# A change to a kernel

A Trainium2 kernel in Tile. Each change is traced through the code before it is run; then its result is given, and at the end why.

## The inputs

The reference program's inputs, by name, type and shape:

~~~text
L0_attn_u: float32 [4, 1024, 128]
L0_attn_A_log: float32 [128, 16]
L0_attn_W_x: float32 [96, 128]
L0_attn_W_dt: float32 [128, 64]
L0_attn_b_dt: float32 [128]
L0_attn_D_param: float32 [128]
L0_ffn_w_router: float32 [8, 128]
L0_ffn_w_up: float32 [8, 512, 128]
L0_ffn_b_up: float32 [8, 512]
L0_ffn_w_down: float32 [8, 128, 512]
L0_ffn_b_down: float32 [8, 128]
L1_attn_w_lin: float32 [496, 128]
L1_ffn_Wqkv: float32 [6, 128, 3072]
L1_ffn_q_scale: float32 [6, 64]
L1_ffn_k_scale: float32 [6, 64]
L1_ffn_Wo: float32 [6, 1024, 128]
L1_ffn_ln_g: float32 [6, 128]
L1_ffn_ln_b: float32 [6, 128]
L1_ffn_W1: float32 [6, 128, 682]
L1_ffn_b1: float32 [6, 682]
L1_ffn_W2: float32 [6, 341, 128]
L1_ffn_b2: float32 [6, 128]
~~~

## The kernel

This version passes the check below. Parts that the changes do not touch are left out, as marked.

~~~python
from contextlib import ExitStack
import numpy as np
import concourse.bass as bass
import concourse.tile as tile
from concourse import mybir
from concourse.masks import make_identity
from concourse._compat import with_exitstack
F32 = mybir.dt.float32
BF16 = mybir.dt.bfloat16
I32 = mybir.dt.int32
AF = mybir.ActivationFunctionType
ALU = mybir.AluOpType
AX = mybir.AxisListType
PSUM = bass.MemoryType.PSUM
P = 128
NB, SEQ, D = 4, 1024, 128
TPB = SEQ // P
BLK = 512
BPB = SEQ // BLK
STATE, RANK = 16, 64
NEXP, UP = 8, 512
SUB = 256
MAXT = 2 * TPB + NEXP - 1
NUC = UP // P
CH, CK, CR = 16, 31, 8
PADL = CK - 1
DEPTH, HEADS, DH, WIN = 6, 16, 64, 32
PRE = 3 * WIN
COLS = PRE + SEQ + 2 * WIN + 2
NBLK = NB * BPB
INNER = HEADS * DH
# ... lines 32 to 45 left out
class Late:
    space = PSUM
    def __init__(self, bank, make=lambda ap: ap):
        self.bank, self.make = bank, make
    def then(self, f):
        return Late(self.bank, lambda ap: f(self.make(ap)))
    def __getitem__(self, key):
        return self.then(lambda ap: ap[key])
    def rearrange(self, *a, **k):
        return self.then(lambda ap: ap.rearrange(*a, **k))
    def to_broadcast(self, shape):
        return self.then(lambda ap: ap.to_broadcast(shape))
    def model(self):
        return self.make(self.bank.like)
    @property
    def shape(self):
        return self.model().shape
# ... lines 63 to 81 stand in the diff
        n *= k
    return n
def extent(ap, flat):
# ... lines 85 to 91 left out
    for st, n in dims[1:]:
        if st:
            part, have = bits, 1
            while have < n:
                more = min(have, n - have)
# ... lines 97 to 103 left out
        out |= bits << (st * k)
    return out
class Order:
# ... lines 107 to 120 stand in the diff
        out = kw.get("out", args[0] if args else None)
        ins = [a for a in list(args) + list(kw.values()) if a is not out]
        ins = [a.ap if isinstance(a, bass.IndirectOffsetOnAxis) else a for a in ins]
        ins = [a for a in ins if isinstance(a, (Late, bass.AP))]
        if op == "matmul" and kw.get("start") is False:
            ins = ins + [out]
# ... lines 127 to 132 stand in the diff
        u.calls.append((op, args, kw))
        first = len(u.calls) == 1
        if self.forced is None:
# ... lines 136 to 138 left out
        elif first:
            u.cost, u.lag = self.forced, self.LAG[engine]
        func = next((a for a in args if isinstance(a, AF)), None)
        if func is not None:
            u.table = self.TABLE.get(str(func).split(".")[-1])
        if engine == "vector":
            u.both = not any(self.in_psum(a) for a in ins + [out]) and (
                len([a for a in ins if free_size(a) > 1]) > 1
            )
        for a in ins:
# ... lines 149 to 155 stand in the diff
    def touch(self, u, a, write):
        if isinstance(a, Late):
            b = a.bank
            if not b.writes:
                u.banks.append(b)
# ... lines 161 to 188 left out
        if v is not u and v.index not in u.before:
            u.before[v.index] = v
            v.after.append((u, read))
    def length(self, engine, op, out, ins, kw):
# ... lines 193 to 210 left out
        if op == "indirect_dma_start":
            side = kw["out"] if kw["out_offset"] is None else kw["in_"]
# ... lines 213 to 215 left out
        wide = [v for v in views if any(st == 0 for st, _ in list(v.ap)[1:])]
        return 0.18 + n * (1.7e-3 if wide or op == "tensor_scalar" else 2.12e-3), 0.08
    def arrange(self):
        units = self.units
        for u in units:
            u.left = len(u.before)
# ... lines 222 to 236 stand in the diff
                for u in line:
                    if u.index >= oldest + self.AHEAD:
                        continue
# ... lines 240 to 246 stand in the diff
                        t = max(t, clock["gpsimd"])
                    elif e == "gpsimd":
                        t = max(t, locked)
                    if u.table and u.table != table:
                        t += 1.28
                    found.append((t, u))
                if not found:
                    continue
                limit = min(t for t, _ in found) + self.NEAR[e]
                t, u = min((f for f in found if f[0] <= limit), key=lambda f: f[1].index)
# ... lines 257 to 263 stand in the diff
            if u.table:
                table = u.table
            clock[e] = t + u.cost
            if u.both:
                locked = clock[e]
            u.end = clock[e] + u.lag
            if e == "sync":
# ... lines 271 to 276 stand in the diff
            result.append((t, u))
# ... lines 278 to 283 stand in the diff
                if v.engine != e:
                    v.ready = max(v.ready, (u.end if read else clock[e]) + 0.08)
                elif read and e != "tensor":
                    v.ready = max(v.ready, u.end + 0.03)
                v.left -= 1
                if not v.left:
                    ready[v.engine].append(v)
        self.units = [u for _, u in result]
        self.times = [t for t, _ in result]
        return max(u.end for u in self.units)
# ... lines 294 to 301 left out
class Taker:
    def __init__(self, order, engine):
        self.order, self.engine = order, engine
    def __getattr__(self, op):
        return lambda *args, **kw: self.order.take(self.engine, op, args, kw)
class Together:
    def __init__(self, order, cost):
        self.order, self.cost = order, cost
# ... lines 310 to 315 stand in the diff
        self.order.open = self.order.forced = None
class Rings:
    def __init__(self, ctx, tc):
        self.pool = ctx.enter_context(tc.tile_pool(name="sb", bufs=1))
        self.held, self.turn = {}, {}
    def tile(self, shape, dt, name, tag=None, bufs=1):
        tag = tag or name
        n = int(np.prod(shape[1:]))
        ring = self.held.setdefault(tag, [])
        if len(ring) < bufs:
            ring.append(self.pool.tile([P, n], dt, tag=f"{tag}_{len(ring)}", name=f"{tag}_{len(ring)}"))
        k = self.turn[tag] = self.turn.get(tag, -1) + 1
        flat = ring[k % len(ring)][: shape[0], :n]
        if len(shape) == 2:
            return flat
        names = "abcd"[: len(shape) - 1]
        sizes = dict(zip(names[1:], shape[2:]))
        return flat.rearrange(f"p ({' '.join(names)}) -> p {' '.join(names)}", **sizes)
@with_exitstack
# ... lines 335 to 345 stand in the diff
        c.nc.give()
MAMBA, CONV = 60.0, 59.0
ALL, CHOSEN = 66.0, 145.0
def merge(jobs):
    done = [0.0] * len(jobs)
    live = list(range(len(jobs)))
    while live:
        k = min(live, key=lambda k: done[k] / jobs[k][1])
        cost = next(jobs[k][0], None)
        if cost is None:
            live.remove(k)
        else:
            done[k] += cost
class Common:
    def __init__(self, ctx, tc, io, out):
        self.io = io
        psum = ctx.enter_context(tc.tile_pool(name="q", bufs=1, space=PSUM))
        banks = [psum.tile([P, 512], F32, name=f"bank{k}") for k in range(7)]
        self.nc = nc = Order(tc.nc, banks)
        self.dma = dma = nc.sync.dma_start
        self.uin = io["u"].rearrange("b (t p) d -> p b t d", p=P)
        self.uout = out.rearrange("b (t p) d -> p b t d", p=P)
        self.sb = const = Rings(ctx, tc)
        dram = ctx.enter_context(tc.tile_pool(name="dram", bufs=1, space=bass.MemoryType.DRAM))
        self.dram = dram
        self.kept = [dram.tile([P, 4, D], F32, name=f"kept{k}") for k in range(NBLK)]
        self.rows = [dram.tile([PADL + SEQ, D], F32, name=f"rows{b}") for b in range(NB)]
# ... lines 373 to 379 left out
        self.x, self.hs = {}, {}
# ... lines 381 to 386 left out
        self.a_neg = const.tile([P, STATE], F32, name="a_neg")
        dma(out=self.wx, in_=io["W_xT"][:, :RANK])
# ... lines 389 to 424 left out
        for rows in self.rows:
# ... lines 426 to 430 left out
        for listed in self.listed:
            dma(
                out=listed.rearrange("(i p) d -> p i d", p=P),
                in_=zero[:, None, :].to_broadcast([P, MAXT, D]),
            )
    def load(self, k):
        b, j = divmod(k, BPB)
# ... lines 438 to 444 stand in the diff
    def inverse_root(self, dst, v, y):
        nc = self.nc
        e = self.sb.tile(list(v.shape), F32, "ne", tag=f"ne{v.shape[1]}", bufs=4)
        nc.vector.tensor_scalar(y.bitcast(I32), v.bitcast(I32), -0.5, MAGIC, ALU.mult, ALU.add)
        for k in range(3):
            nc.vector.tensor_tensor(out=e, in0=y, in1=v, op=ALU.mult)
            nc.vector.scalar_tensor_tensor(e, e, -0.5, y, ALU.mult, ALU.mult)
            nc.vector.scalar_tensor_tensor(dst if k == 2 else y, e, 1.5, y, ALU.add, ALU.mult)
    def layernorm(self, dst, src, n):
        nc = self.nc
        sb = self.sb
        st = sb.tile([P, n, 6], F32, "st", bufs=5)
        mean = sb.tile([P, n], F32, "mean", bufs=6)
        rs = sb.tile([P, n], F32, "rs", bufs=6)
        w = self.tiny()
        mv = w[:, : 2 * n].rearrange("p (g k) -> p g k", k=2)
        for g in range(n):
            nc.vector.bn_stats(out=st[:, g, :], in_=src[:, g, :])
            nc.vector.bn_aggr(out=mv[:, g, :], in_=st[:, g, :])
# ... lines 464 to 480 stand in the diff
                    dst[:, g, :],
                    src[:, g, :],
                    AF.Identity,
                    bias=mean[:, g : g + 1],
                    scale=rs[:, g : g + 1],
                )
    def transpose4(self, name, pieces):
        ps = self.bank(name)
        v = ps.rearrange("p (g f) -> p g f", g=4)
        with self.nc.together(0.11 * len(pieces)):
            for g, piece in enumerate(pieces):
                p, m = piece.shape
                self.nc.tensor.transpose(v[:m, g, :p], piece, self.ident[:p, :p])
        return v
    def norm(self, x, name, tag):
        xn = self.sb.tile([P, 4, D], F32, f"{name}_xn", tag=tag)
        self.layernorm(xn, x, 4)
        return xn
    def turned(self, xn, name):
# ... lines 500 to 520 stand in the diff
        pr = self.bank("pr")
        nc.tensor.matmul(pr[:RANK, :], self.wx, uT, start=True, stop=True)
        nc.scalar.copy(dtr, pr[:RANK, :])
        pb = self.bank("pb")
        nc.tensor.matmul(
            pb, self.wbc.rearrange("p k n -> p (k n)"), uT, start=True, stop=True
# ... lines 527 to 536 left out
        nc.scalar.activation(ex, pz, AF.Abs, bias=self.bdt)
        nc.scalar.activation(ex, ex, AF.Exp, scale=-1.0)
# ... lines 539 to 544 left out
        nc.gpsimd.tensor_tensor(out=dt, in0=dt, in1=y, op=ALU.add)
        nc.gpsimd.tensor_tensor(out=dtu, in0=dt, in1=uT, op=ALU.mult)
        yield 6
        def spread(n, name):
            ps = self.bank(name)
            nc.tensor.matmul(
                ps, self.sel[:, n : n + 1].to_broadcast([P, P]), parts, start=True, stop=True
# ... lines 552 to 566 stand in the diff
            nc.vector.tensor_tensor(
                out=hc, in0=spread(STATE + n, "csel"), in1=h, op=ALU.mult
            )
            if n:
                nc.gpsimd.tensor_tensor(out=y, in0=y, in1=hc, op=ALU.add)
            yield 2.5
# ... lines 573 to 579 stand in the diff
    def route(self, ks):
        nc = self.nc
        n = 4 * len(ks)
        full, row = [P, n, NEXP], [P, n]
        def tile(name, shape):
            flat = self.sb.tile([P, 8 * int(np.prod(shape[1:])) // n], F32, name, tag="e" + name)
            flat = flat[:, : int(np.prod(shape[1:]))]
            if len(shape) == 2:
                return flat
            return flat.rearrange("p (a b) -> p a b", b=shape[2])
        xn = self.sb.tile([P, 8, D], F32, "exn")
        lg = tile("lg", full)
        for i, k in enumerate(ks):
            part = xn[:, 4 * i : 4 * i + 4, :]
            self.layernorm(part, self.x[k], 4)
            yield 4
            xT = self.sb.tile([P, BLK], F32, "eT")
# ... lines 597 to 630 left out
        for i, dst in enumerate((gates, lg)):
# ... lines 632 to 637 left out
    def biases(self, i, gT, gates):
        nc = self.nc
        ps = self.transpose4("gTp", [gates[:, 4 * i + g, :] for g in range(4)])
# ... lines 641 to 643 left out
        with nc.together(0.9):
            for g in range(4):
                nc.tensor.matmul(
                    pa[:, g, :], gT[:NEXP, g * P : (g + 1) * P], self.bdn, start=True, stop=True
                )
        self.biased = pa
    def all_experts(self, k):
# ... lines 651 to 660 stand in the diff
        def up(sub, w):
            hg = []
            for i in range(NUC // 2):
                pu = self.bank("pu").rearrange("p (u f) -> p u f", u=2)
                h = self.sb.tile([P, 2, SUB], F32, "ehg", bufs=4)
                with nc.together(0.88):
# ... lines 667 to 680 left out
        def down(e, sub, w, hg):
            ts = slice(2 * sub, 2 * sub + 2)
            pd = self.bank("pdn")[:, : 2 * D].rearrange("p (g f) -> p g f", g=2)
            with nc.together(1.85):
                for g in range(2):
                    for uc in range(NUC):
                        nc.tensor.matmul(
                            pd[:, g, :],
                            hg[uc // 2][:, uc % 2, g * P : (g + 1) * P],
                            w[:, UP + uc * D : UP + (uc + 1) * D],
# ... lines 691 to 697 stand in the diff
            nc.gpsimd.tensor_tensor(out=acc[:, ts, :], in0=acc[:, ts, :], in1=ye, op=ALU.add)
            yield 1.5
        last = None
        for i in range(2 * NEXP):
            e, sub = divmod(i, 2)
            if sub == 0:
                w = ahead.pop(0)
            for cost, hg in up(sub, w):
                yield cost
            if i == 0:
                yield from self.biases(0, xn[:, :4, :].rearrange("p g f -> p (g f)"), gates)
                nc.scalar.copy(acc, self.biased)
# ... lines 710 to 717 stand in the diff
        self.layernorm(yn, acc, 4)
        nc.gpsimd.tensor_tensor(out=x, in0=x, in1=yn, op=ALU.add)
        yield 4
    def chosen_experts(self, ks):
        nc, dma = self.nc, self.dma
        n = 4 * len(ks)
        nt = 2 * n + NEXP - 1
# ... lines 725 to 727 left out
        def tile(name, shape, dt=F32):
            return self.sb.tile(shape, dt, name, tag="e" + name)
        def at(idx):
            return bass.IndirectOffsetOnAxis(ap=idx, axis=0)
        yield from self.route(ks)
        xn, _, lg, hot, gates, wgt = self.routed
# ... lines 734 to 738 left out
        with nc.together(1.2):
# ... lines 740 to 751 left out
            for t in range(n):
                nc.tensor.matmul(
                    count[:, w : w + NEXP],
                    self.ones,
                    flat[:, t * NEXP : (t + 1) * NEXP],
                    start=t == 0,
                    stop=t == n - 1,
# ... lines 759 to 765 stand in the diff
            in0=count[:, w : w + NEXP][:, :, None].to_broadcast(square),
            in1=self.steps[:, None, :NEXP].to_broadcast(square),
            op=ALU.is_gt,
        )
        nc.vector.tensor_reduce(out=tiles, in_=more, op=ALU.add, axis=AX.X)
        nc.vector.tensor_tensor_scan(ends, self.one8, tiles, 0.0, ALU.mult, ALU.add)
        nc.vector.tensor_tensor(out=starts, in0=ends, in1=tiles, op=ALU.subtract)
        nc.vector.scalar_tensor_tensor(
            lg, starts[:, None, :].to_broadcast(full), float(P), before, ALU.mult, ALU.add
        )
        places = tile("places", [P, 2, n])
        idx = tile("idx", [P, 2, n], I32)
        for i in range(2):
# ... lines 779 to 786 stand in the diff
            in0=self.steps[:, NEXP : NEXP + nt][:, :, None].to_broadcast(wide),
            in1=ends[:, None, : NEXP - 1].to_broadcast(wide),
            op=ALU.is_ge,
        )
        nc.vector.tensor_reduce(out=whose, in_=past, op=ALU.add, axis=AX.X)
        nc.vector.tensor_scalar(
            widx, whose, float(P), self.steps[:, NEXP + MAXT :], ALU.mult, ALU.add
        )
        yield 3
        for t in range(n):
            for i in range(2):
                nc.gpsimd.indirect_dma_start(
                    out=listed[:, :],
                    out_offset=at(idx[:, i, t : t + 1]),
                    in_=xn[:, t, :],
                    in_offset=None,
# ... lines 803 to 809 stand in the diff
            xs = self.sb.tile([P, D], F32, "exs", bufs=2)
            dma(out=xs, in_=listed[i * P : (i + 1) * P, :])
            return w, xs
        def down(i, w, hg):
            pd = self.bank("pdn")[:, :D]
            with nc.together(0.92):
                for u in range(NUC):
                    nc.tensor.matmul(
                        pd,
                        hg[:, u, :],
                        w[:, UP + u * D : UP + (u + 1) * D],
# ... lines 821 to 830 stand in the diff
            px = self.bank("pxs")[:, :P]
            nc.tensor.transpose(px, xs, self.ident)
            xT = self.sb.tile([P, P], F32, "exsT", bufs=2)
            nc.scalar.copy(xT, px)
            yield 1
            pu = self.bank("pu").rearrange("p (u f) -> p u f", u=NUC)
            with nc.together(0.92):
# ... lines 838 to 841 left out
            hg = self.sb.tile([P, NUC, P], F32, "ehg", bufs=4)
            for u in range(NUC):
                nc.scalar.activation(
                    hg[:, u, :], pu[:, u, :], AF.Gelu, bias=w[:, 2 * UP + u : 2 * UP + u + 1]
                )
            yield 2
# ... lines 848 to 855 stand in the diff
        for i, k in enumerate(ks):
            yield from self.biases(i, self.sb.tile([P, BLK], F32, "eT"), gates)
            acc = self.biased
# ... lines 859 to 865 stand in the diff
                    nc.vector.scalar_tensor_tensor(
                        acc[:, g, :], yk, wgt[:, j, t : t + 1], acc[:, g, :], ALU.mult, ALU.add
                    )
            yn = xn[:, :4, :]
            self.layernorm(yn, acc, 4)
            nc.gpsimd.tensor_tensor(out=self.x[k], in0=self.x[k], in1=yn, op=ALU.add)
            yield 5
    def conv(self, k):
        nc, dma = self.nc, self.dma
# ... lines 875 to 880 stand in the diff
        dma(out=rows[r0 : r0 + BLK, :].rearrange("(g p) d -> p g d", p=P), in_=xn)
        yield 4
        xT = self.sb.tile([P, BLK], F32, "cxT")
# ... lines 884 to 894 stand in the diff
                    in_=bass.AP(first.tensor, first.offset, [[D, P], [1, (k1 - k0) * D]]),
                )
                near.append(piece)
            pw = self.bank("pw")
            nc.tensor.matmul(
                pw[:, : CH * CK], xT[:, g * P : (g + 1) * P], self.wl, start=True, stop=True
# ... lines 901 to 930 left out
            for k0, k1 in ((0, 8), (8, CK - half)):
                nc.gpsimd.tensor_tensor(
# ... lines 933 to 935 left out
                    op=ALU.add,
                )
            nc.vector.tensor_reduce(
# ... lines 939 to 961 stand in the diff
        (slice(0, half), h[:half, PRE + c0 : PRE + c0 + n]),
        (slice(half, P), h[half:, PRE + c0 + 1 : PRE + c0 + 1 + n]),
    ]
class Transformer:
    def __init__(self, ctx, c):
        self.c, self.nc, self.io = c, c.nc, c.io
        one = self.sb = c.sb
        self.mask = one.tile([P, 2, 64], BF16, name="mask")
        self.identb = one.tile([P, P], BF16, name="identb")
        self.lng = one.tile([P, DEPTH], F32, name="lng")
        self.lnb = one.tile([P, DEPTH], F32, name="lnb")
        self.b1 = one.tile([P, 2, 3, DEPTH], F32, name="b1")
        self.b2 = one.tile([P, DEPTH], F32, name="b2")
        self.maskf = one.tile([P, 2, 64], F32, name="maskf", tag="exsT", bufs=2)
        self.wvod = [c.dram.tile([P, 2, 8, D], F32, name=f"wvod{l}") for l in range(DEPTH)]
        self.rotd = [c.dram.tile([P, TPB, 4, DH], F32, name=f"rotd{l}") for l in range(DEPTH)]
        self.w, self.rot = {}, {}
    def prepare(self):
        nc, dma, io, c = self.nc, self.c.dma, self.io, self.c
# ... lines 981 to 985 left out
        ):
            dma(out=t, in_=io[k])
        nc.gpsimd.tensor_copy(self.mask, self.maskf)
        nc.gpsimd.tensor_copy(self.identb, c.ident)
        for g in range(2):
# ... lines 991 to 1037 stand in the diff
            w = self.sb.tile([P, INNER], F32, f"wqk{s}")
            self.c.dma(out=w, in_=self.io["Wqkv"][l, :, s * INNER : (s + 1) * INNER])
            self.w["qk", s] = w
    def load_rot(self, i, l, t):
        rot = self.sb.tile([P, 4, DH], F32, "rot", bufs=3)
        self.c.dma(out=rot, in_=self.rotd[l][:, t])
        self.rot[i] = rot
    def load_vo(self, l):
        w = self.sb.tile([P, 2, INNER // P, D], F32, "wvo")
        self.c.dma(out=w, in_=self.wvod[l])
        self.w["vo"] = w
    def load_ffn(self, l):
        dma, io = self.c.dma, self.io
        w1 = self.sb.tile([P, 2 * DI], F32, "w1")
        w2 = self.sb.tile([P, 3, D], F32, "w2")
        dma(out=w1, in_=io["W1"][l])
        dma(out=w2[:, :2, :], in_=io["W2"][l, : 2 * P].rearrange("(k p) d -> p k d", p=P))
        dma(out=w2[: DI - 2 * P, 2, :], in_=io["W2"][l, 2 * P :])
        self.w["ffn"] = w1, w2
    def project(self, i, b, t):
        nc, c = self.nc, self.c
        lhs = c.hs[b][0][:, PRE + t * P : PRE + (t + 1) * P]
        full, half = [P, HEADS, DH], [P, HEADS // 2, DH]
        rs = []
        rot = self.rot.pop(i)
        w = c.tiny()
        ss = w[:, :32]
        for s in range(2):
            r = self.sb.tile(full, F32, "r", tag=f"r{s}", bufs=2)
            rb = self.sb.tile(full, F32, "rb", bufs=2)
            for j in range(2):
                hd = slice(8 * j, 8 * j + 8)
                ps = c.bank("qk")
                nc.tensor.matmul(
# ... lines 1072 to 1078 stand in the diff
                    out=r[:, hd, :], in0=pv, in1=cos.to_broadcast(half), op=ALU.mult
                )
                nc.vector.tensor_tensor(
                    out=rb[:, hd, :].rearrange("p h (k d) -> p h k d", k=2),
                    in0=swapped(ps),
                    in1=sin.rearrange("p (k d) -> p k d", k=2)[:, None].to_broadcast(
# ... lines 1085 to 1110 left out
    def turn(self, rs, kT):
# ... lines 1112 to 1122 left out
    def scores(self, t, qT, kT):
# ... lines 1124 to 1126 left out
        with nc.together(2.0):
# ... lines 1128 to 1131 left out
            for a in range(8):
                for g in range(4):
                    for e in range(2):
                        rows = slice(e * 64, (e + 1) * 64)
# ... lines 1136 to 1145 left out
        at = self.sb.tile([P, 8, 2, 2 * WIN], F32, "at", bufs=2)
# ... lines 1147 to 1162 left out
        return at
    def windows(self, b, t, chunks):
        nc, c = self.nc, self.c
        px = c.bank("px").rearrange("p (g f) -> p g f", f=P)
        with nc.together(0.11 * len(chunks)):
# ... lines 1168 to 1174 stand in the diff
    def mix(self, b, t, at, before):
        nc, c = self.nc, self.c
        xw = self.windows(b, t, range(4))
        if before is None:
            before = self.windows(b, t, (-2, -1))
        aT = self.sb.tile([P, 8, P], F32, "aT", bufs=2)
        for j in range(2):
            pt = c.bank("aTp").rearrange("p (a f) -> p a f", f=P)
            with nc.together(0.45):
                for a in range(4):
                    nc.tensor.transpose(
                        pt[:, a, :], at[:, 4 * j + a].rearrange("p e k -> p (e k)"), c.ident
                    )
            nc.scalar.copy(aT[:, 4 * j : 4 * j + 4, :], pt)
        yield xw
        zT = self.sb.tile([P, 2, 4, 8, WIN], F32, "zT")
        for j in range(2):
            pz = [c.bank("z").rearrange("p (g a q) -> p g a q", g=2, a=8) for e in range(2)]
            with nc.together(0.97):
                for i in range(2):
                    g = 2 * j + i
                    for e in range(2):
                        rows = slice(e * 64, (e + 1) * 64)
# ... lines 1198 to 1210 left out
        py = c.bank("py")
# ... lines 1212 to 1222 left out
        for (rows, src), (_, dst) in zip(halves(h0, t * P, P), halves(h1, t * P, P)):
# ... lines 1224 to 1230 left out
        ps = c.transpose4("fT", [h1[:, c0 + g * P : c0 + (g + 1) * P] for g in range(4)])
        xn = self.sb.tile([P, 4, D], F32, "fxn")
# ... lines 1233 to 1258 left out
        py = c.bank("fy")
        for k, (u0, m) in enumerate(DI_CHUNKS):
            nc.tensor.matmul(py, w2[:m, k, :], prods[k][:m], start=k == 0, stop=k == 2)
        for (rows, src), (_, dst) in zip(halves(h1, j * BLK, BLK), halves(h0, j * BLK, BLK)):
# ... lines 1263 to 1265 left out
    def output(self, b, j):
        nc, c = self.nc, self.c
        h0 = c.hs[b][0]
        half = P // 2
        ps = [c.bank("t_b")[:, : 4 * half].rearrange("p (g f) -> p g f", g=4) for e in range(2)]
# ... lines 1271 to 1274 left out
        yn = self.sb.tile([P, 4, D], F32, "t_yn", tag="fxn")
# ... lines 1276 to 1279 left out
        c.dma(out=xs, in_=c.kept[b * BPB + j])
        nc.gpsimd.tensor_tensor(out=yn, in0=yn, in1=xs, op=ALU.add)
        c.dma(out=c.uout[:, b, 4 * j : 4 * j + 4, :], in_=yn)
    def run(self):
        c = self.c
        tiles = [(b, l, t) for b in range(NB) for l in range(DEPTH) for t in range(TPB)]
        per = DEPTH * TPB
        projected = {}
        def table(i):
# ... lines 1289 to 1291 left out
        def ahead(i):
            table(i + 1)
            if i < len(tiles):
                b, l, t = tiles[i]
                if i == 0:
                    self.load_qk(0)
                projected[i] = self.project(i, b, t)
# ... lines 1299 to 1313 stand in the diff
        self.load_vo(0)
        self.load_ffn(0)
        kT = self.keys(None)
        at = xw = None
        coming = going = None
        for i in range(len(tiles) + 4):
# ... lines 1320 to 1325 left out
            if 0 < i <= len(tiles):
                bm, lm, tm = tiles[i - 1]
                mixing = self.mix(bm, tm, at, xw if tm else None)
                xw = next(mixing)
# ... lines 1330 to 1333 left out
            if i < len(tiles):
                at = self.scores(t, qT, kT)
# ... lines 1336 to 1363 left out
class Line:
    def __init__(self, jobs, share):
        self.jobs, self.share = list(jobs), share
        self.steps, self.done = None, 0.0
    def time(self, t):
        whole = int(t)
        k = whole % 4
        upto = sum(self.share[:k]) + self.share[k] * (t - whole)
        return (whole - k) + upto * 4 / sum(self.share)
    def advance(self, i, part):
        while self.jobs:
            (stage, total), k, first, last = self.jobs[0]
            now = i + part
            if now <= first:
                return
            if self.steps is None:
                self.steps, self.done = stage(k), 0.0
            a, z = self.time(first), self.time(last)
            due = total * (self.time(now) - a) / (z - a)
            while now >= last or self.done < due:
                cost = next(self.steps, None)
                if cost is None:
                    self.jobs.pop(0)
                    self.steps = None
                    break
                self.done += cost
            else:
                return
def rotary():
    f = np.float32
    half = np.arange(0, DH, 2, dtype=f)
# ... lines 1395 to 1400 left out
    rows = []
# ... lines 1402 to 1410 left out
    first = ok & ((np.arange(P)[:, None] >= WIN) | (j >= WIN))
    return np.where(np.stack([first, ok], 1), np.float32(0.0), np.float32(-BIG)).astype(np.float32)
def steps():
    rows = np.concatenate([np.arange(NEXP) * P, np.arange(MAXT)])
    rows = np.broadcast_to(rows, (P, NEXP + MAXT))
# ... lines 1416 to 1461 left out
    given = layouts({k: np.asarray(v) for k, v in inputs.items()})
    arrays = {f"in_{k}": a for k, a in given.items()}
    io = {
        k: nc.dram_tensor(f"in_{k}", a.shape, mybir.dt.from_np(a.dtype), kind="ExternalInput").ap()
        for k, a in given.items()
    }
# ... lines 1468 to 1472 left out
~~~

## The check

Each version is built for the chip and then run in the instruction-level simulator with its race detector on. The run must end, and the outputs must be finite and agree with the reference within bounds. A version can fail by a data race, a semaphore race, a deadlock, NaN or inf, wrong values, a read of memory that it has not written, or a refusal by the build. The simulator fills memory that was never written with NaN and refuses most reads of bytes that still belong to an earlier tile. Tile gives a tile its slot at its first write; tiles of one tag take their slots in the order in which the code first writes them, while other ready work may be reordered; a deadlock over slots is found when the kernel is built.

## Change 1, to the kernel above

~~~diff
--- before.py
+++ after.py
@@ -63,19 +63,20 @@
     def real(self):
         return self.make(self.bank.ap)
 class Bank:
-    def __init__(self, like):
+    def __init__(self, like, name):
+        self.name = name
         self.like, self.ap, self.left, self.writes, self.reads = like, None, 0, [], []
 class Unit:
     __slots__ = (
         "engine", "calls", "cost", "lag", "before", "after", "banks", "uses", "left", "ready",
-        "end", "index", "table", "both", "given",
+        "end", "index", "table", "both", "given", "side",
     )
     def __init__(self, engine, index):
         self.engine, self.index = engine, index
         self.calls, self.cost, self.lag = [], 0.0, 0.0
         self.before, self.after, self.banks, self.uses = {}, [], [], []
         self.left, self.ready, self.end = 0, 0.0, 0.0
-        self.table, self.both, self.given = None, False, False
+        self.table, self.both, self.given, self.side = None, False, False, False
 def free_size(ap):
     n = 1
     for _, k in list(ap.ap)[1:]:
@@ -107,14 +108,15 @@
     AHEAD = 500
     LAG = {"tensor": 0.20, "vector": 0.10, "scalar": 0.12, "gpsimd": 0.08, "sync": 0.0}
     NEAR = {"tensor": 0.05, "vector": 0.05, "scalar": 0.25, "gpsimd": 0.40, "sync": 1.0}
+    MOST = {"qk": 3}
     TABLE = {"Exp": "exp", "Gelu": "gelu", "Ln": "ln"}
     def __init__(self, nc, banks):
         self.nc, self.free = nc, [(0.0, k) for k in range(len(banks))]
         self.psum, self.units, self.seen, self.open = banks, [], {}, None
         for name in self.LAG:
             setattr(self, name, Taker(self, name))
-    def bank(self):
-        return Late(Bank(self.psum[0]))
+    def bank(self, name):
+        return Late(Bank(self.psum[0], name))
     def together(self, cost):
         return Together(self, cost)
     def take(self, engine, op, args, kw):
@@ -127,6 +129,7 @@
         u = self.open
         if u is None or u.engine != engine:
             u = Unit(engine, len(self.units))
+            u.side = self.side
             self.units.append(u)
             if self.open is not None:
                 raise ValueError("another engine in a unit")
@@ -149,7 +152,7 @@
             self.touch(u, a, False)
         self.touch(u, out, True)
         return u
-    forced = None
+    forced, side = None, False
     @staticmethod
     def in_psum(a):
         return isinstance(a, Late) or a.space == PSUM
@@ -222,15 +225,20 @@
         clock = {e: 0.0 for e in self.LAG}
         ready = {e: [u for u in units if u.engine == e and not u.left] for e in self.LAG}
         pipe, table, locked = 0.0, None, 0.0
-        oldest, needy, k_needy = 0, [u for u in units if u.banks], 0
+        oldest, needy = 0, [[u for u in units if u.banks and u.side == k] for k in (False, True)]
+        for line in needy:
+            line.reverse()
         free = list(self.free)
+        held, stuck = {}, False
         result = []
         while len(result) < len(units):
-            while units[oldest].given:
+            while oldest + 1 < len(units) and (units[oldest].given or units[oldest].side):
                 oldest += 1
-            while k_needy < len(needy) and needy[k_needy].given:
-                k_needy += 1
-            eldest = needy[k_needy] if k_needy < len(needy) else None
+            for line in needy:
+                while line and line[-1].given:
+                    line.pop()
+            eldest = [line[-1] for line in needy if line]
+            first = min(eldest, key=lambda u: u.index, default=None)
             best = None
             for e, line in ready.items():
                 found = []
@@ -240,7 +248,10 @@
                     t = max(clock[e], u.ready)
                     if u.banks:
                         n = len(u.banks)
-                        if len(free) < n or (u is not eldest and len(free) < n + 2):
+                        if len(free) < n + (0 if u is first or stuck else 1 if u in eldest else 2):
+                            continue
+                        name = u.banks[0].name
+                        if held.get(name, 0) >= self.MOST.get(name, 9):
                             continue
                         t = max(t, free[n - 1][0])
                     if u.both:
@@ -257,7 +268,11 @@
                 if best is None or t < best[0]:
                     best = t, u
             if best is None:
-                raise ValueError("no unit can be given out")
+                if stuck:
+                    raise ValueError("no unit can be given out")
+                stuck = True
+                continue
+            stuck = False
             t, u = best
             e = u.engine
             ready[e].remove(u)
@@ -271,6 +286,7 @@
                 pipe = max(pipe, t) + (u.lag - 2.0)
                 u.end = pipe + 2.0
             for b in u.banks:
+                held[b.name] = held.get(b.name, 0) + 1
                 b.ap = self.psum[free.pop(0)[1]]
                 b.slot = next(k for k, p in enumerate(self.psum) if p is b.ap)
             u.given = True
@@ -278,6 +294,7 @@
             for b in u.uses:
                 b.left -= 1
                 if not b.left:
+                    held[b.name] -= 1
                     free.append((u.end + 0.08, b.slot))
                     free.sort()
             for v, read in u.after:
@@ -310,6 +327,7 @@
     def __enter__(self):
         o = self.order
         o.open = Unit("tensor", len(o.units))
+        o.open.side = o.side
         o.units.append(o.open)
         o.forced = self.cost
     def __exit__(self, *_):
@@ -335,11 +353,9 @@
 def sandwich(ctx: ExitStack, tc: tile.TileContext, io: dict, out: bass.AP):
     c = Common(ctx, tc, io, out)
     t = Transformer(ctx, c)
-    prepare = t.prepare()
-    for _ in c.mamba(0):
-        next(prepare, None)
-    merge([(c.mamba(1), MAMBA), (c.all_experts(0), ALL), (prepare, 2.0 * DEPTH)])
-    merge([(c.conv(0), CONV), (c.all_experts(1), ALL)])
+    merge([(c.mamba(0), MAMBA), (t.prepare(), 4.0)])
+    merge([(c.mamba(1), MAMBA), (c.all_experts(0), ALL)])
+    merge([(c.conv(0), CONV), (c.all_experts(1), ALL), (c.mamba(2), MAMBA)])
     t.run()
     c.nc.arrange()
     with tc.manual_schedule():
@@ -438,7 +454,7 @@
         self.x[k] = self.sb.tile([P, 4, D], F32, "x", bufs=4)
         self.dma(out=self.x[k], in_=self.uin[:, b, 4 * j : 4 * j + 4, :])
     def bank(self, name):
-        return self.nc.bank()
+        return self.nc.bank(name)
     def tiny(self):
         self.word += 1
         return self.words[:, self.word % 8, :]
@@ -464,17 +480,8 @@
         nc.vector.tensor_scalar(rs, mv[:, :, 1], EPS, None, ALU.add)
         self.inverse_root(rs, rs, w[:, 32 : 32 + n])
         if src.space == PSUM:
-            nc.vector.tensor_copy(mean, mv[:, :, 0])
-            for g in range(n):
-                nc.vector.tensor_scalar(
-                    dst[:, g, :],
-                    src[:, g, :],
-                    mean[:, g : g + 1],
-                    rs[:, g : g + 1],
-                    ALU.subtract,
-                    ALU.mult,
-                )
-        else:
+            pass
+        if True:
             nc.vector.scalar_tensor_tensor(mean, mv[:, :, 0], -1.0, rs, ALU.mult, ALU.mult)
             for g in range(n):
                 nc.scalar.activation(
@@ -500,21 +507,29 @@
         ps = self.transpose4(f"{name}_T", [xn[:, g, :] for g in range(4)])
         return ps.rearrange("p g f -> p (g f)")
     def big(self):
-        return self.sb.tile([P, 4 * BLK], F32, "near", bufs=3)
+        return self.sb.tile([P, 4 * BLK], F32, "near", bufs=2)
     def mamba(self, k):
         nc = self.nc
         j = k % BPB
         if k not in self.x:
             self.load(k)
         x = self.x[k]
-        big = [self.big() for _ in range(3)]
-        uT, dt, y, dtu = [big[0][:, i * BLK : (i + 1) * BLK] for i in range(4)]
-        ex, w, spare = [big[1][:, i * BLK : (i + 1) * BLK] for i in range(3)]
-        parts = big[1][:, 3 * BLK :].bitcast(BF16)[:, :BLK]
-        abs_, hs = [[big[2][:, (2 * i + e) * BLK : (2 * i + e + 1) * BLK] for e in range(2)] for i in range(2)]
-        hcs = [spare, self.sb.tile([P, BLK], F32, "cxT")]
+        if k == 1:
+            pieces = [
+                self.sb.tile([P, 2, BLK], F32, f"r{i % 2}", bufs=2)[:, e, :]
+                for i in range(4)
+                for e in range(2)
+            ]
+            parts = self.sb.tile([P, 2, BLK], F32, "at", bufs=2)[:, 0, :]
+        else:
+            pieces = [self.sb.tile([P, BLK], F32, f"m{i}") for i in range(8)]
+            parts = self.sb.tile([P, BLK // 2], F32, "m8")
+        uT, dt, y, dtu, ex, w = pieces[:6]
+        hcs, states = pieces[4:6], pieces[6:8]
+        parts = parts.bitcast(BF16)[:, :BLK]
         dtr = y[:RANK]
-        xn = self.norm(x, "m", "cxn")
+        xn = y.rearrange("p (g d) -> p g d", g=4)
+        self.layernorm(xn, x, 4)
         yield 4
         nc.scalar.copy(uT, self.turned(xn, "m"))
         yield 2
@@ -552,15 +567,14 @@
             )
             return ps
         for n in range(STATE):
-            ab = abs_[n % 2]
-            nc.scalar.activation(ab, dt, AF.Exp, scale=self.a_neg[:, n : n + 1])
-            h = hs[n % 2]
+            h = states[n % 2]
+            nc.scalar.activation(h, dt, AF.Exp, scale=self.a_neg[:, n : n + 1])
             hc = hcs[n % 2] if n else y
             db = spread(n, "db")
             nc.vector.tensor_tensor(out=db, in0=db, in1=dtu, op=ALU.mult)
             state = self.carry[n % 2][:, n : n + 1]
             nc.vector.tensor_tensor_scan(
-                h, ab, db, state if j else 0.0, ALU.mult, ALU.add
+                h, h, db, state if j else 0.0, ALU.mult, ALU.add
             )
             if j < BPB - 1:
                 nc.scalar.copy(state, h[:, BLK - 1 :])
@@ -573,7 +587,7 @@
         nc.vector.scalar_tensor_tensor(y, uT, self.dpar, y, ALU.mult, ALU.add)
         yield 2
         ps = self.transpose4("m_b", [y[:, g * P : (g + 1) * P] for g in range(4)])
-        yn = self.sb.tile([P, 4, D], F32, "m_yn", tag="cxn")
+        yn = uT.rearrange("p (g d) -> p g d", g=4)
         self.layernorm(yn, ps, 4)
         nc.gpsimd.tensor_tensor(out=x, in0=x, in1=yn, op=ALU.add)
         yield 4
@@ -651,10 +665,10 @@
         nc, dma = self.nc, self.dma
         x = self.x[k]
         def weights(e):
-            w = self.sb.tile([P, 2 * UP + NUC], F32, "ewt", bufs=3)
+            w = self.sb.tile([P, 2 * UP + NUC], F32, "ewt", bufs=2)
             dma(out=w, in_=self.io["w_ex"][e * P : (e + 1) * P, :])
             return w
-        ahead = [weights(0), weights(1)]
+        ahead = [weights(0)]
         yield from self.route([k])
         xn, xT, _, _, gates, _ = self.routed
         acc = xn[:, 4:8, :]
@@ -691,7 +705,7 @@
                             start=uc == 0,
                             stop=uc == NUC - 1,
                         )
-            ye = self.sb.tile([P, 2, D], F32, "ey", bufs=3)
+            ye = self.sb.tile([P, 2, D], F32, "ey", bufs=2)
             nc.vector.tensor_tensor(
                 out=ye, in0=pd, in1=gates[:, ts, e : e + 1].to_broadcast([P, 2, D]), op=ALU.mult
             )
@@ -710,8 +724,8 @@
                 yield 2
             if last:
                 yield from down(*last)
-            if sub == 0 and e + 2 < NEXP:
-                ahead.append(weights(e + 2))
+            if sub == 0 and e + 1 < NEXP:
+                ahead.append(weights(e + 1))
             last = e, sub, w, hg
         yield from down(*last)
         yn = xn[:, :4, :]
@@ -759,7 +773,11 @@
                 )
         before = count[:, :w].rearrange("p (t e) -> p t e", e=NEXP)
         square = [P, NEXP, NEXP]
-        more, tiles = tile("more", square), tile("tiles", [P, NEXP])
+        wide = [P, nt, NEXP - 1]
+        past = tile("past", wide)
+        more = past.rearrange("p t e -> p (t e)")[:, : NEXP * NEXP]
+        more = more.rearrange("p (e m) -> p e m", e=NEXP)
+        tiles = tile("tiles", [P, NEXP])
         ends, starts = tile("ends", [P, NEXP]), tile("starts", [P, NEXP])
         nc.vector.tensor_tensor(
             out=more,
@@ -779,8 +797,7 @@
             nc.vector.tensor_tensor(out=hot[i], in0=hot[i], in1=lg, op=ALU.mult)
             nc.vector.tensor_reduce(out=places[:, i, :], in_=hot[i], op=ALU.add, axis=AX.X)
         nc.vector.tensor_copy(idx, places)
-        wide = [P, nt, NEXP - 1]
-        past, whose = tile("past", wide), tile("whose", [P, nt])
+        whose = tile("whose", [P, nt])
         widx = tile("widx", [P, nt], I32)
         nc.vector.tensor_tensor(
             out=past,
@@ -803,7 +820,7 @@
                 )
                 yield 1
         def fetch(i):
-            w = self.sb.tile([P, 2 * UP + NUC], F32, "ewt", bufs=3)
+            w = self.sb.tile([P, 2 * UP + NUC], F32, "ewt", bufs=2)
             nc.gpsimd.indirect_dma_start(
                 out=w, out_offset=None, in_=self.io["w_ex"], in_offset=at(widx[:, i : i + 1])
             )
@@ -821,10 +838,10 @@
                         start=u == 0,
                         stop=u == NUC - 1,
                     )
-            ye = self.sb.tile([P, 2, D], F32, "ey", bufs=3)[:, 0, :]
+            ye = self.sb.tile([P, 2, D], F32, "ey", bufs=2)[:, 0, :]
             nc.scalar.copy(ye, pd)
             dma(out=results[i * P : (i + 1) * P, :], in_=ye)
-        ahead = [fetch(0), fetch(1)]
+        ahead = [fetch(0)]
         last = None
         for i in range(nt):
             w, xs = ahead.pop(0)
@@ -848,8 +865,8 @@
             if last:
                 down(*last)
             last = i, w, hg
-            if i + 2 < nt:
-                ahead.append(fetch(i + 2))
+            if i + 1 < nt:
+                ahead.append(fetch(i + 1))
             yield 1
         down(*last)
         yield 1
@@ -859,7 +876,7 @@
             for g in range(4):
                 t = 4 * i + g
                 for j in range(2):
-                    yk = self.sb.tile([P, 2, D], F32, "ey", bufs=3)[:, 0, :]
+                    yk = self.sb.tile([P, 2, D], F32, "ey", bufs=2)[:, 0, :]
                     nc.gpsimd.indirect_dma_start(
                         out=yk, out_offset=None, in_=results[:, :], in_offset=at(idx[:, j, t : t + 1])
                     )
@@ -875,6 +892,7 @@
         b, j = divmod(k, BPB)
         x, rows = self.x.pop(k), self.rows[b]
         half = (CK + 1) // 2
+        size = 1 if b == 0 else 4
         xn = self.norm(x, "c", "cxn")
         yield 4
         r0 = PADL + j * BLK
@@ -884,11 +902,14 @@
         nc.scalar.copy(xT, self.turned(xn, "c"))
         yield 2
         y = self.sb.tile([P, 4, D], F32, "cy", tag="cxn")
+        turn = 0
         for g in range(4):
             t0 = j * BLK + g * P
             near = []
             for k0, k1 in ((0, half), (half, CK)):
-                piece = self.big().rearrange("p (k h r) -> p k h r", h=CH, r=CR)
+                piece = self.sb.tile([P, 4 * BLK], F32, "zT") if k == 0 and turn % 3 == 2 else self.big()
+                turn += 1
+                piece = piece.rearrange("p (k h r) -> p k h r", h=CH, r=CR)
                 first = rows[t0 + k0 : t0 + k0 + 1, :]
                 dma(
                     out=piece[:, : k1 - k0].rearrange("p k h r -> p (k h r)"),
@@ -939,23 +960,29 @@
                 out=y[:, g, :], in_=flat[0].rearrange("p k f -> p f k"), op=ALU.add, axis=AX.X
             )
             yield 1.25
-        self.layernorm(y, y, 4)
+            if g % size == size - 1:
+                self.finish(k, x, y, slice(g + 1 - size, g + 1))
+                yield 10 * size / 4
+    def finish(self, k, x, y, ts):
+        nc = self.nc
+        b, j = divmod(k, BPB)
+        n = ts.stop - ts.start
+        x, y = x[:, ts, :], y[:, ts, :]
+        self.layernorm(y, y, n)
         nc.gpsimd.tensor_tensor(out=x, in0=x, in1=y, op=ALU.add)
-        yield 4
-        dma(out=self.kept[k], in_=x)
-        if j == 0:
+        self.dma(out=self.kept[k][:, ts, :], in_=x)
+        if b not in self.hs:
             self.hs[b] = [
                 self.sb.tile([P, COLS], F32, f"hs{i}", bufs=2 - i) for i in range(2)
             ]
             for h in self.hs[b][: 2 if b == 0 else 1]:
                 nc.gpsimd.memset(h[:, : PRE + 1], 0.0)
                 nc.gpsimd.memset(h[:, PRE + SEQ :], 0.0)
-        tn = self.norm(x, "t", "cxn")
-        yield 4
-        ps = self.turned(tn, "t")
-        for part, dst in halves(self.hs[b][0], j * BLK, BLK):
-            nc.scalar.copy(dst, ps[part])
-        yield 2
+        self.layernorm(y, x, n)
+        ps = self.transpose4("t_T", [y[:, g, :] for g in range(n)])
+        ps = ps.rearrange("p g f -> p (g f)")
+        for part, dst in halves(self.hs[b][0], j * BLK + ts.start * P, n * P):
+            nc.scalar.copy(dst, ps[part][:, : n * P])
 def halves(h, c0, n):
     half = P // 2
     return [
@@ -991,47 +1018,48 @@
             for k, (c0, m) in enumerate(DI_CHUNKS):
                 dma(out=self.b1[:m, g, k, :], in_=io["b1T"][g * DI + c0 : g * DI + c0 + m, :])
         yield 0
-        for l in range(DEPTH):
-            wvwo = self.sb.tile([P, 2, INNER // P, D], F32, "zT")
-            wv, wo = wvwo[:, 0], wvwo[:, 1]
-            wvo = self.sb.tile([P, 2, INNER // P, D], F32, "wvo")
-            dma(out=wv, in_=io["WvT"][l])
-            dma(out=wo, in_=io["Wo"][l].rearrange("(k p) d -> p k d", p=P))
-            for j in range(2):
-                pair = [c.bank("vo") for e in range(2)]
-                with nc.together(1.0):
-                    for a in range(4):
-                        for e in range(2):
-                            rows = slice(e * 64, (e + 1) * 64)
-                            nc.tensor.matmul(
-                                pair[e][:, a * P : (a + 1) * P],
-                                wv[rows, 4 * j + a, :],
-                                wo[rows, 4 * j + a, :],
-                                start=True,
-                                stop=True,
-                            )
-                for e in range(2):
-                    nc.scalar.copy(
-                        wvo[:, e, 4 * j : 4 * j + 4, :].rearrange("p a d -> p (a d)"), pair[e]
-                    )
-            dma(out=self.wvod[l], in_=wvo)
+        yield from self.prepare_layer(0)
+    def prepare_layer(self, l):
+        nc, dma, io, c = self.nc, self.c.dma, self.io, self.c
+        for j in range(2):
+            both = self.sb.tile([P, 8, D], F32, "exn")
+            wv, wo = both[:, :4], both[:, 4:]
+            dma(out=wv, in_=io["WvT"][l][:, 4 * j : 4 * j + 4])
+            dma(
+                out=wo,
+                in_=io["Wo"][l, 4 * j * P : 4 * (j + 1) * P].rearrange("(k p) d -> p k d", p=P),
+            )
+            pair = [c.bank("vo") for e in range(2)]
+            with nc.together(1.0):
+                for a in range(4):
+                    for e in range(2):
+                        rows = slice(e * 64, (e + 1) * 64)
+                        nc.tensor.matmul(
+                            pair[e][:, a * P : (a + 1) * P],
+                            wv[rows, a, :],
+                            wo[rows, a, :],
+                            start=True,
+                            stop=True,
+                        )
+            for e in range(2):
+                wvo = self.sb.tile([P, BLK], F32, "eT")
+                nc.scalar.copy(wvo, pair[e])
+                dma(
+                    out=self.wvod[l][:, e, 4 * j : 4 * j + 4, :].rearrange("p a d -> p (a d)"),
+                    in_=wvo,
+                )
             yield 1
-            scl = self.sb.tile([P, 4, DH], F32, "rot", bufs=3)
-            dma(
-                out=scl.rearrange("p s d -> p (s d)"),
-                in_=io["qk_scale"][l].rearrange("s d -> (s d)").partition_broadcast(P),
-            )
-            for h in range(2):
-                ts = slice(4 * h, 4 * h + 4)
-                rot = self.sb.tile([P, 4, 4 * DH], F32, "rb", bufs=2)
-                dma(out=rot, in_=io["rot"][:, ts].rearrange("p t s d -> p t (s d)"))
-                nc.gpsimd.tensor_tensor(
-                    out=rot,
-                    in0=rot,
-                    in1=scl.rearrange("p s d -> p (s d)")[:, None, :].to_broadcast([P, 4, 4 * DH]),
-                    op=ALU.mult,
-                )
-                dma(out=self.rotd[l][:, ts].rearrange("p t s d -> p t (s d)"), in_=rot)
+        for h in range(2):
+            scl = self.sb.tile([P, 2, D], F32, "ey", bufs=2).rearrange("p a b -> p (a b)")
+            dma(out=scl, in_=io["qk_scale"][l].rearrange("s d -> (s d)").partition_broadcast(P))
+            ts = slice(4 * h, 4 * h + 4)
+            rot = self.sb.tile([P, 8, D], F32, "exn").rearrange("p t d -> p (t d)")
+            rot = rot.rearrange("p (t k) -> p t k", t=4)
+            dma(out=rot, in_=io["rot"][:, ts].rearrange("p t s d -> p t (s d)"))
+            nc.gpsimd.tensor_tensor(
+                out=rot, in0=rot, in1=scl[:, None, :].to_broadcast([P, 4, 4 * DH]), op=ALU.mult
+            )
+            dma(out=self.rotd[l][:, ts].rearrange("p t s d -> p t (s d)"), in_=rot)
             yield 1
     def load_qk(self, l):
         for s in range(2):
@@ -1072,7 +1100,7 @@
                     ps, lhs, self.w["qk", s][:, j * 512 : (j + 1) * 512], start=True, stop=True
                 )
                 pv = ps.rearrange("p (h d) -> p h d", d=DH)
-                sq = self.sb.tile(half, F32, "sq", bufs=3)
+                sq = self.sb.tile(half, F32, "sq", bufs=2)
                 nc.scalar.activation(sq, pv, AF.Square)
                 cos, sin = rot[:, 2 * s, None, :], rot[:, 2 * s + 1]
                 nc.vector.tensor_tensor(
@@ -1168,7 +1196,7 @@
             for i, g in enumerate(chunks):
                 c0 = PRE + t * P + (g - 1) * WIN
                 nc.tensor.transpose(px[:, i, :], c.hs[b][0][:, c0 : c0 + P], c.ident)
-        xw = self.sb.tile([P, 4, P], F32, "xw", bufs=3)
+        xw = self.sb.tile([P, 4, P], F32, "xw", bufs=2)
         n = len(chunks)
         nc.scalar.copy(xw[:, 4 - n :, :], px[:, :n, :])
         return xw
@@ -1299,15 +1327,17 @@
                 if t == TPB - 1 and i + 1 < len(tiles):
                     self.load_qk((l + 1) % DEPTH)
         M, E, C = (c.mamba, MAMBA), (c.chosen_experts, CHOSEN), (c.conv, CONV)
-        experts = [(E, (2, 3), 18, 30), (E, (4, 5), 56, 78), (E, (6, 7), 84, 118)]
-        others = [(C, 1, 0, 2.6), (M, 2, 2.6, 11), (M, 3, 11, 18), (M, 4, 18, 30)]
-        others += [(C, 2, 30, 38), (C, 3, 38, 46), (M, 5, 46, 56), (M, 6, 56, 67)]
-        others += [(M, 7, 67, 78), (C, 4, 78, 87), (C, 5, 87, 97), (C, 6, 118, 130)]
-        others += [(C, 7, 130, 144)]
-        lines = [Line(experts, [1.45, 1.0, 0.05, 1.5]), Line(others, [1.1, 1.0, 0.8, 1.1])]
+        experts = [(E, (2, 3), 8, 26), (E, (4, 5), 52, 70), (E, (6, 7), 98, 118)]
+        mambas = [(M, 3, 0, 8), (M, 4, 10, 32), (M, 5, 32, 52), (M, 6, 52, 74), (M, 7, 74, 98)]
+        convs = [(C, 1, 0, 2.6), (C, 2, 26, 35), (C, 3, 35, 44), (C, 4, 70, 80), (C, 5, 80, 90), (C, 6, 118, 127), (C, 7, 127, 138)]
+        layers = [((self.prepare_layer, 4.0), l, 1.6 * l - 1.6, 1.6 * l) for l in range(1, DEPTH)]
+        lines = [Line(experts, [1.45, 1.0, 0.05, 1.5])]
+        lines += [Line(jobs, [1.1, 1.0, 0.8, 1.1]) for jobs in (convs, mambas, layers)]
         def along(i, part):
+            c.nc.side = True
             for line in lines:
                 line.advance(i, part)
+            c.nc.side = False
         table(0)
         ahead(0)
         ahead(1)
~~~

### Trace

1. Hunks in order.
 - `Bank` gains a `name`, `Unit` gains `side`, and `MOST = {"qk": 3}` caps live "qk" banks. `arrange` gets two reversed `needy` lists, `held` counts and a `stuck` retry.
 - `sandwich` reorders its merges: mamba(0) with `prepare`, mamba(1) with all_experts(0), then conv(0), all_experts(1) and mamba(2).
 - `layernorm` from PSUM now takes the scalar path.
 - Tag "near" goes from 3 to 2 buffers. `mamba` gets new buffers: tags m0 to m8, or for `k == 1` tags r0, r1 and "at".
 - The states are scanned in place, and `yn` lies in `uT`.
 - "ewt" and "ey" drop to 2, with prefetch depth 1. `more` lies inside `past`.
 - `conv` uses "zT" as a third piece for k=0. `finish` is split out, by group for b=0.
 - `prepare_layer` uses "exn", "eT" and "ey". "sq" and "xw" drop to 2. `run` has four `Line`s and sets `side`.

2. Space, in bytes per partition. Added in `mamba`: m0 to m7 take 8·2048 = 16384 and m8 takes 1024, total 17408. Removed: near 8192, ewt 1032·4 = 4128, ey 1024, sq 2048, xw 2048, total 17440, and 256 more for `more`. The sum falls slightly, so the SBUF total does not grow.

3. `arrange`. Question: can the reversed lists return a wrong eldest? `line.reverse()` puts the oldest last, and `line[-1].given` pops from that end, so `eldest` holds the oldest of each side. `first` needs `n` banks, an eldest n+1, others n+2. With nothing found, `stuck` relaxes this once and is cleared on success. `held[b.name]` rises when a bank is given and falls when `b.left` reaches zero, for the same name. The "qk" consumers need no bank, so the cap can drain. `oldest + 1 < len(units)` stops an overrun; the last unit may then hold the index, harmlessly. No stall follows from the printed lines.

4. `layernorm` from PSUM: `mean` becomes -mean·rs and ACT computes Identity(rs·src + mean), with [P,1] bias and scale. The Trainium skill's ScalarE page gives `func(scale * in + bias)` with PSUM operands allowed. The value is the same.

5. Ring sizes for shared tags, since the first caller fixes a size. r0/r1: 2·512 = 1024 against 16·64 = 1024. at: 1024 against 8·2·64 = 1024. zT: 2048 against 2·4·8·32 = 2048. exn is 1024 for both users and eT 512 for both. ey is 256, and `scl` is 4·64 = 256. past: nt = 23 gives 161, and `more` takes 64 of them, reduced into `tiles` before `past` is written. The sizes close.

6. mamba for k = 0 and 2: `pieces` are m0 to m7, each its own tag, so eight distinct buffers. `hcs = pieces[4:6]` reuses `ex` and `w`, which the printed loop no longer reads. `yn` lies in `uT`, whose last read is the `scalar_tensor_tensor` before the transposes. The in-place scan reads h[t] as it writes h[t]. These are consistent.

7. mamba(1) takes the other branch:
   `self.sb.tile([P, 2, BLK], F32, f"r{i % 2}", bufs=2)[:, e, :] for i in range(4) for e in range(2)`.
   Question: does one `i` yield both halves of one buffer? The call is inside the inner loop, so it is made eight times. `Rings.tile` advances every time: `k = self.turn[tag] = self.turn.get(tag, -1) + 1`, then `ring[k % len(ring)]`. By hand:
   - i=0: e=0 is r0 turn 0, r0_0 half 0; e=1 is turn 1, r0_1 half 1.
   - i=1: r1_0 half 0, then r1_1 half 1.
   - i=2: r0 turn 2 is r0_0 half 0 again; turn 3 is r0_1 half 1 again.
   - i=3: r1_0 half 0 and r1_1 half 1 again.
   Starting from another turn keeps the pattern, because each `i` advances its ring by exactly two. So pieces[4..7] are the same bytes as pieces[0..3].

8. Names that result: `uT` = `ex` = hcs[0]; `dt` = `w` = hcs[1]; `y` = states[0]; `dtu` = states[1]. The order is followed through the code.
   - `nc.scalar.activation(ex, pz, AF.Abs, ...)` and the Exp after it overwrite `uT`, which `dtu = dt * uT` reads later. That input is already lost.
   - n=0: `h` is `y`, and y = csel·h, tolerable.
   - n=1: `h` is `dtu`. The Exp overwrites `dtu`, and `in0=db, in1=dtu` then multiplies by that decay. `hc` is `dt`, so C·h replaces the time step.
   - n=2: `h` is `y`, so the accumulated output is destroyed. The Exp now reads a `dt` that is a signed product.
   - n=3 to n=15: each odd n writes C·h into `dt` again.
   Does `Order` protect this? It orders accesses to the same bytes, so the overwriting is faithfully serialised. No race or unwritten read arises, only wrong data, on every schedule.

9. Finite or not? The proper `dt` is positive and `a_neg` negative by its name, so the decay is at most 1. After n=1, `dt` has both signs, so exp(a_neg·dt) exceeds 1 at many positions. The scan over 512 columns multiplies such factors. At n=3 the scan's result goes into `dt` through hc, and at n=4 and 5 that larger signed `dt` is the exponent. Each odd n feeds back what the exponentials enlarged, about seven times. An fp32 exponential overflows near 88, which such feedback readily passes. How large B and C are depends on weights not printed, and lines 539 to 544 are left out. A finite garbage result therefore remains possible, but runaway is more likely. The layernorm and x + yn would carry such a finite result to block 1 and to the outputs.

10. Remaining places. `prepare_layer(l)` for l=1..5 spans 0 to 8, while the first experts start after 8 (`if now <= first: return`). Layer 5 has `last` = 8.0, and whether a call lands exactly on 8.0 lies in left-out lines. `wvod`/`rotd` of layer 1 are issued by 1.6, before tile 8. `conv(0)`'s "zT" piece ends before `t.run()`. `finish` transposes n = 1 group for b=0 and copies only `ps[part][:, : n * P]`, so no unwritten PSUM is read.

11. Weighing: the aliasing of step 7 is certain on every schedule and needs no left-out line. The build, space and bank lending show nothing that stops it earlier. The forecast is that block 1's Mamba output is destroyed, with overflow to inf or NaN the likelier form and merely wrong finite values the alternative.

Verdict before the run: it produces NaN or inf (chance of passing: 4 in 100).

### Result

The version produced NaN or inf.

~~~text
NonfiniteError: dt.float32@r0_1_155_set+512:[[1024, 128], [1, 512]]_acted has 32896 nonfinite elements, 50.1953125%
~~~

## Trying a fix

Step 7 found it: the tile call sits inside the loop over `e`. The message's r0_1 at +512, 512 columns, is its half 1, both `pieces[1]` (`dt`) and `pieces[5]` (`w`, `hcs[1]`). One call per `i` must supply two halves.

~~~diff
--- before.py
+++ after.py
@@ -516,9 +516,6 @@
         x = self.x[k]
         if k == 1:
-            pieces = [
-                self.sb.tile([P, 2, BLK], F32, f"r{i % 2}", bufs=2)[:, e, :]
-                for i in range(4)
-                for e in range(2)
-            ]
+            pairs = [self.sb.tile([P, 2, BLK], F32, f"r{i % 2}", bufs=2) for i in range(4)]
+            pieces = [pair[:, e, :] for pair in pairs for e in range(2)]
             parts = self.sb.tile([P, 2, BLK], F32, "at", bufs=2)[:, 0, :]
         else:
~~~

Four calls now take r0_0, r1_0, r0_1 and r1_1, and both halves of each are used, so the eight pieces are distinct bytes. The rings keep two buffers of 1024 columns, so the space total is unchanged, and `project` takes them only after `mamba(1)` has been issued. The remaining risk is a second fault in the new interleaving of jobs, in bank lending or in left-out lines; the printed lifetimes of the shared rings appear to close. Chance of passing: 82 in 100.

The patched version passed the check.

By the printed calls the eight regions of `mamba(1)` are now distinct, and the pass bears out that the aliasing was what the check met and that the bank lending and the interleaving finish; the patched version was not run on a chip. The patch cures the aliasing, adds no order and gives up no part of the change. But "the printed lifetimes of the shared rings appear to close" is false for "xw": at t=1 `windows` takes the buffer that still holds `before`. `mix` is another place to mend.

## Why change 1 failed

The rule comes from `Rings.tile`: one call, one turn, and a slice after the call does not hold the turn back. Before the change, `mamba` took whole "near" tiles once each and cut all of these names but `hcs[1]`, a "cxT" tile, from them. A chip would be harmed too, because `Order` keeps the overwriting order and the data is lost there as well.

A second fault follows from the same rule. At t=0 `mix` takes `windows(b, t, range(4))` and then `before`, which fills both "xw" buffers. At t=1 the new windows take the first buffer again, while `before` is the tile in it. The three buffers before the change kept that tile. The reads of `before` stand in left-out lines and likely come after that write, so `mix` then gets tile 1's own windows in place of tile 0's. The pass shows only that the outputs stayed within the bounds. Taking `before` first at t=0 would mend it with two buffers.

The trace in hindsight. Steps 7 and 8 decided it: the eight turns and the resulting aliases are right. Step 2 is false in "1032": 2·512 + 4 = 1028, times 4 is 4112, which the padding of SBUF tiles to 32 bytes makes 4128, so "total 17440" stands, above 17408. Step 9's "runaway is more likely" is not settled: the message names the bytes of `dt` and `w`, and does not give the turn of the loop. The result settles that non-finite values come. Step 1 noted that "xw" drops to 2, but no step replayed its turns, and step 10 omitted it. The patched version keeps that order of calls and passed, so the check did not catch it; its effect on the values was not measured.

To carry over. When a change cuts several buffers out of a rotating tag, count the `tile` calls, comprehension loops included, and write down slot and half for each name. Where a tag's `bufs` shrinks, replay the turns up to the last read of each tile still held; a pass within bounds does not replace that count.
